# A change to a kernel

A Trainium2 kernel in Tile. Each change is traced through the code before it is run; then its result is given, and at the end why.

## The inputs

From the reference program:

~~~python
kernel_name = 'mk_prb_d1_jaxref_r4_c800f6'
_drawn_inputs = setup_inputs
def setup_inputs(seed: int=0):
    np.random.seed(seed)
    _w = jnp.asarray
    def _L0_attn_setup():
        import jax, jax.numpy as jnp
        import numpy as np
        B, S, D = (2, 512, 256)
        N_HEADS, N_KV_HEADS = (16, 4)
        HEAD_DIM = D // N_HEADS
        KV_GROUPS = N_HEADS // N_KV_HEADS
        ROPE_BASE = 10000.0
        def _apply_rope(t, cos, sin):
            t1, t2 = jnp.split(t, 2, axis=-1)
            return jnp.concatenate([t1 * cos - t2 * sin, t1 * sin + t2 * cos], axis=-1)
        key = jax.random.key(seed)
        ks = jax.random.split(key, 5)
        s = 0.02
        return {'x': jax.random.normal(ks[0], (B, S, D), dtype=jnp.float32), 'wq': jax.random.normal(ks[1], (D, D), dtype=jnp.float32) * s, 'wk': jax.random.normal(ks[2], (D, N_KV_HEADS * HEAD_DIM), dtype=jnp.float32) * s, 'wv': jax.random.normal(ks[3], (D, N_KV_HEADS * HEAD_DIM), dtype=jnp.float32) * s, 'wo': jax.random.normal(ks[4], (D, D), dtype=jnp.float32) * s}
    _L0_attn_in = _L0_attn_setup()
    def _L0_ffn_setup():
        import jax, jax.numpy as jnp
        import numpy as np
        B, N, D = (4, 512, 256)
        SPARSITY = 0.01
        key = jax.random.key(seed)
        k1, k2, k3 = jax.random.split(key, 3)
        x = jax.random.normal(k1, (B, N, D), dtype=jnp.float32)
        spatial = jax.random.normal(k2, (D, D), dtype=jnp.float32) * 0.02
        freq = jnp.fft.fft(spatial, axis=-1)
        k = int(D * SPARSITY)
        mag = jnp.abs(freq)
        kth = jax.lax.top_k(mag, k)[0][:, -1:]
        w_sparse = jnp.where(mag >= kth, freq, 0.0 + 0j)
        bias = jax.random.normal(k3, (D,), dtype=jnp.float32) * 0.01
        return {'x': x, 'w_freq_real': jnp.real(w_sparse).astype(jnp.float32), 'w_freq_imag': jnp.imag(w_sparse).astype(jnp.float32), 'bias': bias}
    _L0_ffn_in = _L0_ffn_setup()
    _d = {'L0_attn_x': _L0_attn_in['x'], 'L0_attn_wq': _L0_attn_in['wq'], 'L0_attn_wk': _L0_attn_in['wk'], 'L0_attn_wv': _L0_attn_in['wv'], 'L0_attn_wo': _L0_attn_in['wo'], 'L0_ffn_w_freq_real': _L0_ffn_in['w_freq_real'], 'L0_ffn_w_freq_imag': _L0_ffn_in['w_freq_imag'], 'L0_ffn_bias': _L0_ffn_in['bias']}
    _x0 = _d['L0_attn_x']
    _d['L0_attn_x'] = jax.random.normal(jax.random.fold_in(jax.random.key(seed), 1), (2, 2048, 256), dtype=_x0.dtype)
    del _x0
    return _d
def setup_inputs(seed=0):
    import zlib
    import numpy as np
    out = dict(_drawn_inputs(seed))
    spreads = {}
    factors = {'L0_attn_wq': 8.0,
     'L0_attn_wk': 8.0,
     'L0_attn_wv': 8.0,
     'L0_attn_wo': 8.0,
     'L0_ffn_bias': 27.383}
    for name, (base, spread) in spreads.items():
        noise = np.random.default_rng([zlib.crc32(name.encode()), seed]).standard_normal(out[name].shape)
        drawn = base * np.exp(spread * noise) if base else spread * noise
        out[name] = jnp.asarray(drawn.astype(out[name].dtype))
    for name, factor in factors.items():
        out[name] = (out[name] * factor).astype(out[name].dtype)
    return out
~~~

## The kernel

This version passes the check below. Lines that stand in the diff are not repeated here, as marked.

~~~python
from contextlib import ExitStack
import numpy as np
import concourse.bass as bass
import concourse.tile as tile
from concourse import mybir
from concourse.masks import make_identity
from concourse._compat import with_exitstack
F32 = mybir.dt.float32
BF16 = mybir.dt.bfloat16
AF = mybir.ActivationFunctionType
ALU = mybir.AluOpType
AX = mybir.AxisListType
PSUM = bass.MemoryType.PSUM
P = 128
EPS = 1e-5
NEG = -1e30
@with_exitstack
def tile_attn_plus_spectral_ffn(
    ctx: ExitStack,
    tc: tile.TileContext,
    x: bass.AP,
    wq: bass.AP,
    wk: bass.AP,
    wv: bass.AP,
    wo: bass.AP,
    w_re: bass.AP,
    w_im: bass.AP,
    bias: bass.AP,
    rope: bass.AP,
    dft: bass.AP,
# ... lines 31 to 37 stand in the diff
    NH = D // DH
    NG = NH // NKV
    KVD = NKV * DH
    QD = 32
# ... lines 42 to 83 stand in the diff
    nc.vector.tensor_copy(ident_h, ident)
    masks = []
    for name, sign in (("mask", 1), ("mask_t", -1)):
        m = const.tile([P, P], BF16, tag=name, name=name)
        nc.gpsimd.memset(m, 0.0)
        nc.gpsimd.affine_select(
            out=m, in_=m, pattern=[[-sign, P]], compare_op=ALU.is_ge, fill=NEG, base=0,
            channel_multiplier=sign,
        )
        masks.append(m)
# ... lines 94 to 147 stand in the diff
                        ps, w[:, c, cols], f[:, c, :],
# ... lines 149 to 364 stand in the diff
]
def _rope_table(s, half):
    freq = np.float32(1.0) / np.float32(10000.0) ** (
        np.arange(half, dtype=np.float32) / np.float32(half)
    )
    ang = (np.arange(s, dtype=np.float32)[:, None] * freq[None, :]).astype(np.float64)
    t = np.stack([np.cos(ang), np.sin(ang), -np.sin(ang)], axis=1).astype(np.float32)
    return np.ascontiguousarray(t.reshape(s // P, P, 3 * half).transpose(1, 0, 2)).reshape(P, -1)
def _dft_table(d):
    k = np.outer(np.arange(d), np.arange(d)) % d
    ang = 2.0 * np.pi * k / d
    return np.stack([np.cos(ang), np.sin(ang)]).astype(np.float32)
def kernel(**inputs):
    import concourse.bacc as _bacc
    from concourse.bass_utils import run_bass_kernel_spmd as _run
    nc = _bacc.Bacc("TRN2", target_bir_lowering=False, num_devices=1)
    arrays, args = {}, []
    def give(name, a):
        a = np.ascontiguousarray(a)
        arrays[name] = a
        args.append(nc.dram_tensor(name, a.shape, mybir.dt.from_np(a.dtype), kind="ExternalInput").ap())
    for name in _INS:
        give(f"in_{name}_dram", inputs[name])
    b, s, d = inputs["L0_attn_x"].shape
    give("rope_dram", _rope_table(s, 8))
    give("dft_dram", _dft_table(d))
    args.append(nc.dram_tensor("out_0_dram", (b, s, d), F32, kind="ExternalOutput").ap())
    with tile.TileContext(nc) as tc:
        tile_attn_plus_spectral_ffn(tc, *args)
    r = _run(nc, [arrays], core_ids=[0])
    return r.results[0]["out_0_dram"]
~~~

## The check

Each version is built for the chip and then run in the instruction-level simulator with its race detector on. The run must end, and the outputs must be finite and agree with the reference within bounds. A version can fail by a data race, a semaphore race, a deadlock, NaN or inf, wrong values, a read of memory that it has not written, or a refusal by the build. The simulator fills memory that was never written with NaN and refuses most reads of bytes that still belong to an earlier tile. Tile gives a tile its slot at its first write; tiles of one tag take their slots in the order in which the code first writes them, while other ready work may be reordered; a deadlock over slots is found when the kernel is built. The race detector takes semaphore waits and drains, with what follows from them, as order. Queue order serves between TensorE's matmuls and transposes, except in the row-tile case below; on another engine it does not order a compute instruction's write after an earlier compute instruction's read, whatever the distance. It also counts as data races, when nothing orders them, two engines on one PSUM bank and 32-partition quadrant, reads included; two matmuls from different row tiles of one tiling mode into one bank and quadrant; and two Pool instructions in which different Q7 cores both read or both write the same 16 partitions, the cores being counted from each operand's start partition. A wait on an engine's compute instruction covers its earlier compute instructions. Most reads of SBUF or PSUM bytes last written under another tensor's name are refused, padding included.

## Change 1, to the kernel above

~~~diff
--- before.py
+++ after.py
@@ -31,7 +31,8 @@
     out: bass.AP,
 ):
     nc = tc.nc
-    B, S, D = x.shape
+    _, S, D = x.shape
+    B = x.shape[0]
     DH = 16
     HALF = DH // 2
     NKV = wk.shape[1] // DH
@@ -42,42 +43,55 @@
     SB = 512
     NI = SB // P
     NJ = S // SB
-    NBLK = B * NJ
     NK = D // P
     SCALE = DH ** -0.5
-    NQK = NH + NKV
+    NC = NK + 1
+    HP = P // 2
+    QPART = "hhmhmlm"
+    KPART = "hmhlmhl"
+    KC = DH * len(QPART)
+    KA = KC + 3
+    blocks = [(b, j) for j in range(NJ) for b in range(B)]
+    NB = len(blocks)
+    at_block = {bj: n for n, bj in enumerate(blocks)}
     const = ctx.enter_context(tc.tile_pool(name="const", bufs=1))
-    work = ctx.enter_context(tc.tile_pool(name="work", bufs=3))
-    esp = ctx.enter_context(tc.tile_pool(name="es", bufs=6))
+    work = ctx.enter_context(tc.tile_pool(name="work", bufs=1))
+    ps_st = ctx.enter_context(tc.tile_pool(name="ps_st", bufs=3, space=PSUM))
     ps_s = ctx.enter_context(tc.tile_pool(name="ps_s", bufs=2, space=PSUM))
     ps_av = ctx.enter_context(tc.tile_pool(name="ps_av", bufs=1, space=PSUM))
-    ps_m = ctx.enter_context(tc.tile_pool(name="ps_m", bufs=3, space=PSUM))
-    def bank(name):
-        return ps_m.tile([P, 512], F32, tag="m", name=name)
-    xb = [const.tile([P, NI, D], F32, tag=f"x{n}", name=f"x{n}") for n in range(NBLK)]
-    for n in range(NBLK):
-        b, j = divmod(n, NJ)
-        nc.sync.dma_start(
-            out=xb[n], in_=x[b, j * SB : (j + 1) * SB, :].rearrange("(i p) d -> p i d", p=P)
-        )
-    wqkv = const.tile([P, NK, D + 2 * KVD], F32, name="wqkv")
-    at = 0
-    for w in (wq, wk, wv):
-        nc.scalar.dma_start(
-            out=wqkv[:, :, at : at + w.shape[1]], in_=w.rearrange("(c p) n -> p c n", p=P)
-        )
-        at += w.shape[1]
+    def pair_bank(name, dt=F32):
+        return ps_s.tile([P, 2, SB * 4 // mybir.dt.size(dt)], dt, tag="s", name=name)
+    order = ctx.enter_context(tc.manual_schedule())
+    def block_rows(n):
+        b, j = blocks[n]
+        return x[b, j * SB : (j + 1) * SB, :].rearrange("(i p) d -> p i d", p=P)
+    xt = {}
+    def load_x(n):
+        xt[n] = work.tile([P, NI, D], F32, tag="xt", bufs=2, name=f"xt{n}")
+        nc.sync.dma_start(out=xt[n], in_=block_rows(n))
+    load_x(0)
+    wq_sb = const.tile([P, NK, D], F32, name="wq_sb")
+    nc.scalar.dma_start(out=wq_sb, in_=wq.rearrange("(c p) n -> p c n", p=P))
+    wk_sb = const.tile([P, NK, KVD], F32, name="wk_sb")
+    nc.scalar.dma_start(out=wk_sb, in_=wk.rearrange("(c p) n -> p c n", p=P))
+    wv_sb = const.tile([P, NK, KVD], F32, name="wv_sb")
+    nc.scalar.dma_start(out=wv_sb, in_=wv.rearrange("(c p) n -> p c n", p=P))
     trig = const.tile([P, S // P, 3, HALF], F32, name="trig")
     nc.scalar.dma_start(out=trig, in_=rope.rearrange("p (t k d) -> p t k d", k=3, d=HALF))
+    xs = {}
+    load_x(1)
+    xs[1] = xt[1]
+    for n in range(2, NB):
+        xs[n] = work.tile([P, NI, D], F32, tag="es", bufs=6, name=f"xs{n}")
+        nc.sync.dma_start(out=xs[n], in_=block_rows(n))
     wo_sb = const.tile([P, NK, D], F32, name="wo_sb")
-    wre = const.tile([P, NK, D], F32, name="wre")
-    wim = const.tile([P, NK, D], F32, name="wim")
-    dc = const.tile([P, NK, D], F32, name="dc")
-    ds_ = const.tile([P, NK, D], F32, name="ds")
-    for t, src in ((wre, w_re), (wim, w_im), (dc, dft[0]), (ds_, dft[1]), (wo_sb, wo)):
-        nc.gpsimd.dma_start(out=t, in_=src.rearrange("(c p) n -> p c n", p=P))
     bias_sb = const.tile([P, D], F32, name="bias_sb")
     nc.gpsimd.dma_start(out=bias_sb, in_=bias.partition_broadcast(P))
+    nc.gpsimd.dma_start(out=wo_sb, in_=wo.rearrange("(c p) n -> p c n", p=P))
+    spec = {}
+    for name, src in (("wre", w_re), ("wim", w_im), ("dc", dft[0]), ("ds", dft[1])):
+        spec[name] = work.tile([P, NK, D], F32, tag="attT", bufs=4, name=name)
+        nc.gpsimd.dma_start(out=spec[name], in_=src.rearrange("(c p) n -> p c n", p=P))
     ident = const.tile([P, P], F32, name="ident")
     make_identity(nc, ident)
     ident_h = const.tile([P, P], BF16, name="ident_h")
@@ -94,54 +108,77 @@
     mask, mask_t = masks
     eps = const.tile([P, 1], F32, name="eps")
     nc.vector.memset(eps, EPS)
-    qkp = []
-    for i in range(NI):
-        t = const.tile([P, NQK, QD], F32, tag=f"qkp{i}", name=f"qkp{i}")
-        nc.vector.memset(t, 0.0)
-        nc.vector.memset(t[:, NH:NQK, DH : DH + 1], 1.0)
-        qkp.append(t)
-    mean = {}
-    rstd = {}
-    def row_stats(lo, hi):
-        m = (hi - lo) * NI
-        mv = const.tile([P, m, 2], F32, tag=f"mv{lo}", name=f"mv{lo}")
-        for n in range(lo, hi):
+    rstd, shift = {}, {}
+    def row_stats(blks, tiles):
+        m = len(blks) * NI
+        mv = const.tile([P, m, 2], F32, tag=f"mv{blks[0]}", name=f"mv{blks[0]}")
+        for k, n in enumerate(blks):
             for i in range(NI):
-                st = work.tile([P, 6], F32, tag="bn", name=f"bn{n}_{i}")
-                nc.vector.bn_stats(st, xb[n][:, i, :])
-                nc.vector.bn_aggr(mv[:, (n - lo) * NI + i, :], st)
-        sd = const.tile([P, m], F32, tag=f"sd{lo}", name=f"sd{lo}")
+                st = work.tile([P, 6], F32, tag="bn", bufs=3, name=f"bn{n}_{i}")
+                nc.vector.bn_stats(st, tiles[n][:, i, :])
+                nc.vector.bn_aggr(mv[:, k * NI + i, :], st)
+        sd = const.tile([P, m], F32, tag=f"sd{blks[0]}", name=f"sd{blks[0]}")
         nc.scalar.activation(sd, mv[:, :, 1], AF.Sqrt, bias=eps)
-        rs = const.tile([P, m], F32, tag=f"rs{lo}", name=f"rs{lo}")
+        rs = const.tile([P, m], F32, tag=f"rs{blks[0]}", name=f"rs{blks[0]}")
         nc.vector.reciprocal(rs, sd)
-        for n in range(lo, hi):
+        sh = const.tile([P, m], F32, tag=f"sh{blks[0]}", name=f"sh{blks[0]}")
+        nc.vector.scalar_tensor_tensor(sh, mv[:, :, 0], -1.0, rs, ALU.mult, ALU.mult)
+        for k, n in enumerate(blks):
             for i in range(NI):
-                at = (n - lo) * NI + i
-                mean[n, i] = mv[:, at, 0:1]
+                at = k * NI + i
                 rstd[n, i] = rs[:, at : at + 1]
+                shift[n, i] = sh[:, at : at + 1]
+    wp = const.tile([P, NK, NC, P], F32, name="wp")
+    def order_weights():
+        for f in range(2):
+            cols = slice(f * HP, (f + 1) * HP)
+            for k in range(NK):
+                nc.vector.tensor_copy(
+                    wp[:, k, 0:NK, cols].rearrange("p c (e h) -> p c e h", h=NKV),
+                    wq_sb[:, k, :].rearrange("p (c f h e) -> p f c e h", c=NK, f=2, h=NKV)[:, f],
+                )
+            nc.vector.tensor_copy(
+                wp[:, :, NK, cols].rearrange("p k (e h) -> p k e h", h=NKV),
+                wk_sb.rearrange("p k (h e) -> p k e h", h=NKV),
+            )
+    cs = const.tile([P, NJ, 2, SB], F32, name="cs")
+    def rotary_table(j):
+        ex = work.tile([P, NI, 2, P], F32, tag="raw", name=f"trx{j}")
+        for f in range(2):
+            for a, e, k in ((0, 0, 0), (0, 1, 0), (1, 0, 2), (1, 1, 1)):
+                at = f * HP + e * QD
+                nc.vector.tensor_copy(
+                    ex[:, :, a, at : at + QD].rearrange("p i (d h) -> p i d h", h=NKV),
+                    trig[:, j * NI : (j + 1) * NI, k, :]
+                    .unsqueeze(3)
+                    .to_broadcast([P, NI, HALF, NKV]),
+                )
+        ps = pair_bank(f"ps_tr{j}")
+        for i in range(NI):
+            for a in range(2):
+                nc.tensor.transpose(ps[:, a, i * P : (i + 1) * P], ex[:, i, a, :], ident)
+        nc.scalar.copy(cs[:, j, :, :], ps)
     mff = const.tile([P, NK, D], F32, name="mff")
     def spectral_matrix():
-        neg_s = const.tile([P, NK, D], F32, name="neg_s")
+        wre, wim, dc, ds_ = (spec[k] for k in ("wre", "wim", "dc", "ds"))
+        neg_s = work.tile([P, NK, D], F32, tag="den", bufs=2, name="neg_s")
+        at_ = work.tile([P, NK, D], F32, tag="den", bufs=2, name="at_")
+        et_ = work.tile([P, NK, D], F32, tag="avs", bufs=2, name="et_")
         nc.gpsimd.tensor_scalar(neg_s, ds_, -1.0, None, ALU.mult)
-        at_ = const.tile([P, NK, D], F32, name="at_")
-        et_ = const.tile([P, NK, D], F32, name="et_")
-        for o in range(NK):
+        pieces = []
+        def left(o, dst, parts):
             cols = slice(o * P, (o + 1) * P)
-            for dst, parts in (
-                (at_, ((wre, dc), (wim, ds_))),
-                (et_, ((wim, dc), (wre, neg_s))),
-            ):
-                ps = bank("ps_ff")[:, :D]
-                for a, (w, f) in enumerate(parts):
-                    for c in range(NK):
-                        nc.tensor.matmul(
-                            ps, w[:, c, cols], f[:, c, :],
-                            start=(a == 0 and c == 0), stop=(a == 1 and c == NK - 1),
-                        )
-                nc.scalar.mul(dst[:, o, :], ps, 1.0 / D)
-        for r in range(NK):
+            ps = pair_bank(f"ps_ff{o}")[:, 0, :D]
+            for a, (w, f) in enumerate(parts):
+                for c in range(NK):
+                    nc.tensor.matmul(
+                        ps, w[:, c, cols], f[:, c, :],
+                        start=(a == 0 and c == 0), stop=(a == 1 and c == NK - 1),
+                    )
+            nc.scalar.mul(dst[:, o, :], ps, 1.0 / D)
+        def right(r):
             cols = slice(r * P, (r + 1) * P)
-            ps = bank("ps_mff")[:, :D]
+            ps = pair_bank(f"ps_mff{r}")[:, 0, :D]
             for a, (w, f) in enumerate(((at_, dc), (et_, neg_s))):
                 for c in range(NK):
                     nc.tensor.matmul(
@@ -149,216 +186,309 @@
                         start=(a == 0 and c == 0), stop=(a == 1 and c == NK - 1),
                     )
             nc.scalar.copy(mff[:, r, :], ps)
-    kT, va, xnT, qT = {}, {}, {}, {}
-    def stage_a(n):
-        b, j = divmod(n, NJ)
-        kT[n] = const.tile([P, SB], F32, tag=f"kT{n}", name=f"kT{n}")
-        va[n] = const.tile([P, NI, NKV, QD], F32, tag=f"va{n}", name=f"va{n}")
-        xnT[n] = work.tile([P, NK, SB], F32, tag="xnT", name=f"xnT{n}")
-        qT[n] = work.tile([P, NG, SB], F32, tag="qT", name=f"qT{n}")
-        nc.gpsimd.memset(va[n], 1.0)
-        q1 = {}
-        def project(i):
-            rows = slice(i * P, (i + 1) * P)
-            xn = work.tile([P, D], F32, tag="xn", name=f"xn{n}_{i}")
-            nc.vector.tensor_scalar(
-                xn, xb[n][:, i, :], mean[n, i], rstd[n, i], ALU.subtract, ALU.mult
-            )
-            tp = bank(f"tpx{n}_{i}")
+        for o in range(NK):
+            pieces.append(lambda o=o: left(o, at_, ((wre, dc), (wim, ds_))))
+            pieces.append(lambda o=o: left(o, et_, ((wim, dc), (wre, neg_s))))
+        for r in range(NK):
+            pieces.append(lambda r=r: right(r))
+        return pieces
+    xnT, va, kst, qst = {}, {}, {}, {}
+    def project(n):
+        b, j = blocks[n]
+        eng = nc.vector if n < 2 else nc.gpsimd
+        t = {}
+        def norm():
+            t["xn"] = xt[n]
+            for i in range(NI):
+                eng.tensor_scalar(
+                    t["xn"][:, i, :], xt[n][:, i, :], rstd[n, i], shift[n, i], ALU.mult, ALU.add
+                )
+            va[n] = const.tile([P, NI, NKV, QD], F32, tag=f"va{n}", name=f"va{n}")
+            nc.gpsimd.memset(va[n], 1.0)
+            kst[n] = const.tile([P, NKV, SB], BF16, tag=f"kst{n}", name=f"kst{n}")
+            nc.gpsimd.memset(kst[n][96:P, :, :], 1.0)
+            for g in range(NG):
+                qst[n, g] = work.tile([P, NKV, SB], BF16, tag="qst", bufs=8, name=f"qst{n}_{g}")
+        def transpose_x():
+            xnT[n] = work.tile([P, NK, SB], F32, tag="xnT", bufs=3, name=f"xnT{n}")
+            ps = pair_bank(f"ps_x{n}")
             for c in range(NK):
-                nc.tensor.transpose(tp[:, c * P : (c + 1) * P], xn[:, c * P : (c + 1) * P], ident)
-            nc.scalar.copy(
-                xnT[n][:, :, rows], tp[:, : NK * P].rearrange("p (c s) -> p c s", c=NK)
-            )
-            pj = bank(f"pj{n}_{i}")
-            nw = D + 2 * KVD
-            for c in range(NK):
-                nc.tensor.matmul(
-                    pj[:, :nw], xnT[n][:, c, rows], wqkv[:, c, :],
-                    start=(c == 0), stop=(c == NK - 1),
-                )
-            nc.scalar.copy(
-                va[n][:, i, :, 0:DH],
-                pj[:, D + KVD : nw].rearrange("p (h d) -> p h d", d=DH),
-            )
-            t = j * NI + i
-            def tr(which, reps):
-                return trig[:, t, which : which + 1, :].to_broadcast([P, reps, HALF])
-            ra = work.tile([P, NQK, 2, HALF], F32, tag="ra", name=f"ra{n}_{i}")
-            rb = work.tile([P, NQK, 2, HALF], F32, tag="rb", name=f"rb{n}_{i}")
-            qk = pj[:, : D + KVD].rearrange("p (h e d) -> p h e d", e=2, d=HALF)
-            nc.vector.tensor_tensor(
-                ra.rearrange("p h e d -> p (h e) d"),
-                pj[:, : D + KVD].rearrange("p (m d) -> p m d", d=HALF),
-                tr(0, 2 * NQK), ALU.mult,
-            )
-            nc.vector.tensor_tensor(rb[:, :, 0, :], qk[:, :, 1, :], tr(2, NQK), ALU.mult)
-            nc.vector.tensor_tensor(rb[:, :, 1, :], qk[:, :, 0, :], tr(1, NQK), ALU.mult)
-            nc.gpsimd.tensor_tensor(
-                qkp[i][:, :, 0:DH],
-                ra.rearrange("p h e d -> p h (e d)"),
-                rb.rearrange("p h e d -> p h (e d)"),
-                ALU.add,
-            )
-            tk = bank(f"tk{n}_{i}")
-            nc.tensor.transpose(
-                tk[:, :P], qkp[i][:, NH:NQK, :].rearrange("p h d -> p (h d)"), ident
-            )
-            nc.vector.tensor_copy(kT[n][:, rows], tk[:, :P])
-            tq = bank(f"tq{n}_{i}")
-            transpose_q(tq, i)
-            q1[i] = work.tile([P, NG, P], F32, tag="q1", name=f"q1_{n}_{i}")
-            nc.scalar.copy(q1[i].rearrange("p g s -> p (g s)"), tq)
-        def transpose_q(ps, i):
-            for g in range(NG):
-                nc.tensor.transpose(
-                    ps[:, g * P : (g + 1) * P],
-                    qkp[i][:, g * NKV : (g + 1) * NKV, :].rearrange("p h d -> p (h d)"),
-                    ident,
-                )
-        mx = {}
-        def row_max(i, g, c):
-            if i not in mx:
-                mx[i] = work.tile([P, NH, NJ], F32, tag="mx", name=f"mx{n}_{i}")
-            wd = SB if c < j else (i + 1) * P
-            for h in range(NKV):
-                rows = slice(QD * h, QD * h + DH)
-                ps = bank(f"sm{n}_{i}_{g}_{c}_{h}")
-                nc.tensor.matmul(
-                    ps[:, :wd], q1[i][rows, g, :], kT[n - j + c][rows, :wd],
-                    start=True, stop=(c < j),
-                )
-                if c == j:
-                    nc.tensor.matmul(
-                        ps[:, wd - P : wd], ident_h, mask, start=False, stop=True
-                    )
-                nc.vector.tensor_reduce(
-                    mx[i][:, g * NKV + h, c : c + 1], ps[:, :wd], AX.X, ALU.max
-                )
-        def finish(i):
-            nc.vector.tensor_reduce(
-                qkp[i][:, 0:NH, DH : DH + 1], mx[i][:, :, : j + 1], AX.X, ALU.max, negate=True
-            )
-            tq = bank(f"tr{n}_{i}")
-            transpose_q(tq, i)
-            nc.scalar.copy(
-                qT[n][:, :, i * P : (i + 1) * P], tq.rearrange("p (g s) -> p g s", g=NG)
-            )
-        units = []
-        for i in range(NI):
-            units.append(lambda i=i: project(i))
-            for g in range(NG):
-                for c in range(j + 1):
-                    units.append(lambda i=i, g=g, c=c: row_max(i, g, c))
-            units.append(lambda i=i: finish(i))
-        units.append(
-            lambda: nc.gpsimd.tensor_tensor(
-                xb[n], xb[n], bias_sb.unsqueeze(1).to_broadcast([P, NI, D]), ALU.add
-            )
-        )
-        return units
-    def stage_b(n):
-        b, j = divmod(n, NJ)
-        nt = (j + 1) * NI
-        att = work.tile([P, NI, D], F32, tag="att", bufs=2, name=f"att{n}")
-        units = []
-        def group(g):
-            av = []
-            es = {}
-            def scores(t):
-                lo = max(0, t - j * NI) * P
-                kb, kc = kT[n - j + t // NI], (t % NI) * P
-                for pr in range(NKV // 2):
-                    ps = ps_s.tile([P, 2, SB], F32, tag="s", name=f"s{n}_{g}_{t}_{pr}")
-                    for e in range(2):
-                        h = 2 * pr + e
-                        rows = slice(QD * h, QD * h + DH + 1)
-                        nc.tensor.matmul(
-                            ps[:, e, lo:], kb[rows, kc : kc + P], qT[n][rows, g, lo:],
-                            start=True, stop=(t < j * NI),
-                        )
-                        if t >= j * NI:
-                            nc.tensor.matmul(
-                                ps[:, e, lo : lo + P], ident_h, mask_t, start=False, stop=True
-                            )
-                    et = esp.tile([P, 2, SB], F32, tag="es", name=f"es{n}_{g}_{t}_{pr}")
-                    nc.scalar.activation(et[:, :, lo:], ps[:, :, lo:], AF.Exp, scale=SCALE)
-                    es[t, pr] = et
-            def values(t):
-                if t == 0:
-                    av.append(ps_av.tile([P, SB], F32, tag="av", name=f"av{n}_{g}"))
-                lo = max(0, t - j * NI) * P
-                for h in range(NKV):
-                    nc.tensor.matmul(
-                        av[0][QD * h : QD * (h + 1), lo:],
-                        va[n - j + t // NI][:, t % NI, h, :],
-                        es[t, h // 2][:, h % 2, lo:],
-                        start=(t == 0), stop=(t == nt - 1),
-                    )
-            def normalize():
-                av_sb = work.tile([P, SB], F32, tag="av_sb", bufs=2, name=f"avs{n}_{g}")
-                nc.vector.tensor_copy(av_sb, av[0])
-                tp = bank(f"tpa{n}_{g}")
                 for i in range(NI):
                     nc.tensor.transpose(
-                        tp[:, i * P : (i + 1) * P], av_sb[:, i * P : (i + 1) * P], ident
+                        ps[:, c, i * P : (i + 1) * P], t["xn"][:, i, c * P : (c + 1) * P], ident
                     )
-                heads = tp.rearrange("p (i h d) -> p i h d", i=NI, d=QD)
-                rec = work.tile([P, NI, NKV], F32, tag="rec", bufs=2, name=f"rec{n}_{g}")
-                nc.vector.reciprocal(rec, heads[:, :, :, DH])
-                nc.vector.tensor_tensor(
-                    att[:, :, g * KVD : (g + 1) * KVD].rearrange("p i (h d) -> p i h d", d=DH),
-                    heads[:, :, :, 0:DH],
-                    rec.unsqueeze(3).to_broadcast([P, NI, NKV, DH]),
-                    ALU.mult,
+            nc.scalar.copy(xnT[n], ps)
+        def features(ps, c):
+            for k in range(NK):
+                nc.tensor.matmul(
+                    ps, wp[:, k, c, :], xnT[n][:, k, :], start=(k == 0), stop=(k == NK - 1)
                 )
-            def step(t):
-                if t < nt:
-                    scores(t)
-                if t > 0:
-                    values(t - 1)
-            for t in range(nt + 1):
-                units.append(lambda t=t: step(t))
-            units.append(normalize)
-        def output(i):
-            rows = slice(i * P, (i + 1) * P)
-            tp = bank(f"tpo{n}_{i}")
-            for c in range(NK):
+        def proj_q(c):
+            if c == 0:
+                t["raw"] = work.tile([P, NC, SB], F32, tag="raw", name=f"raw{n}")
+            ps = pair_bank(f"ps_q{n}_{c}")[:, 0, :]
+            features(ps, c)
+            nc.scalar.copy(t["raw"][:, c, :], ps)
+        def proj_k():
+            proj_q(NK)
+            t["sw"] = work.tile([P, NC, SB], F32, tag="sw", name=f"sw{n}")
+            for at in range(0, P, HP):
+                one, two = slice(at, at + QD), slice(at + QD, at + HP)
+                nc.sync.dma_start(out=t["sw"][one, :, :], in_=t["raw"][two, :, :])
+                nc.sync.dma_start(out=t["sw"][two, :, :], in_=t["raw"][one, :, :])
+        def proj_v():
+            ps = pair_bank(f"ps_v{n}")[:, 0, :]
+            pv = ps[:, : NI * KVD].rearrange("p (i n) -> p i n", i=NI)
+            for i in range(NI):
+                for k in range(NK):
+                    nc.tensor.matmul(
+                        pv[:, i, :], xnT[n][:, k, i * P : (i + 1) * P], wv_sb[:, k, :],
+                        start=(k == 0), stop=(k == NK - 1),
+                    )
+            nc.scalar.copy(va[n][:, :, :, 0:DH], pv.rearrange("p i (h d) -> p i h d", d=DH))
+        def table(a):
+            return cs[:, j, a, :].unsqueeze(1).to_broadcast([P, NC, SB])
+        def rot_a():
+            t["ra"] = work.tile([P, NC, SB], F32, tag="ra", name=f"ra{n}")
+            eng.tensor_tensor(t["ra"], t["raw"], table(0), ALU.mult)
+        def rot_b():
+            eng.tensor_tensor(t["sw"], t["sw"], table(1), ALU.mult)
+        def rot_c():
+            eng.tensor_tensor(t["raw"], t["ra"], t["sw"], ALU.add)
+        def stack(part):
+            src = t["part"][:, "hml".index(part), :, :]
+            for a in range(len(QPART)):
+                rows = slice(a * DH, (a + 1) * DH)
+                if KPART[a] == part:
+                    nc.sync.dma_start(out=kst[n][rows, :, :], in_=src[0:HP, NK, :])
+                for g in range(NG):
+                    if QPART[a] == part:
+                        at = g % 2 * HP
+                        nc.sync.dma_start(
+                            out=qst[n, g][rows, :, :], in_=src[at : at + HP, g // 2, :]
+                        )
+        def part_h():
+            t["part"] = work.tile([P, 3, NC, SB], BF16, tag="part", name=f"part{n}")
+            eng.tensor_copy(t["part"][:, 0], t["raw"])
+            stack("h")
+        def part_r():
+            eng.tensor_tensor(t["ra"], t["raw"], t["part"][:, 0], ALU.subtract)
+        def part_m():
+            eng.tensor_copy(t["part"][:, 1], t["ra"])
+            stack("m")
+        def part_l():
+            eng.tensor_tensor(t["part"][:, 2], t["ra"], t["part"][:, 1], ALU.subtract)
+            stack("l")
+        return [
+            norm, transpose_x, lambda: proj_q(0), lambda: proj_q(1), proj_k, proj_v, rot_a, rot_b, rot_c,
+            part_h, part_r, part_m, part_l,
+        ]
+    units = [(n, g) for n in range(NB) for g in range(NG)]
+    def maxima(n, g):
+        b, j = blocks[n]
+        t = {}
+        slots = []
+        def row_max(i, k, pr):
+            if "mx" not in t:
+                t["mx"] = work.tile([P, NI, NKV, NJ], F32, tag="mx", bufs=3, name=f"mx{n}_{g}")
+            wd = SB if k < j else (i + 1) * P
+            ps = pair_bank(f"sm{n}_{g}_{i}_{k}_{pr}")
+            for e in range(2):
+                h = 2 * pr + e
+                nc.tensor.matmul(
+                    ps[:, e, :wd],
+                    qst[n, g][0:KC, h, i * P : (i + 1) * P],
+                    kst[at_block[b, k]][0:KC, h, :wd],
+                    start=True, stop=(k < j),
+                )
+                if k == j:
+                    nc.tensor.matmul(
+                        ps[:, e, wd - P : wd], ident_h, mask, start=False, stop=True
+                    )
+            nc.vector.tensor_reduce(
+                t["mx"][:, i, 2 * pr : 2 * pr + 2, k], ps[:, :, :wd], AX.X, ALU.max
+            )
+        def parts():
+            nm = work.tile([P, NI, NKV], F32, tag="nm", bufs=2, name=f"nm{n}_{g}")
+            nc.vector.tensor_reduce(
+                nm, t["mx"][:, :, :, : j + 1], AX.X, ALU.max, negate=True
+            )
+            t["np"] = work.tile([P, NI, 3, NKV], BF16, tag="np", bufs=2, name=f"np{n}_{g}")
+            nc.vector.tensor_copy(t["np"][:, :, 0, :], nm)
+            nc.vector.tensor_tensor(nm, nm, t["np"][:, :, 0, :], ALU.subtract)
+            nc.vector.tensor_copy(t["np"][:, :, 1, :], nm)
+            nc.vector.tensor_tensor(t["np"][:, :, 2, :], nm, t["np"][:, :, 1, :], ALU.subtract)
+        def spread():
+            ps = pair_bank(f"ps_m{n}_{g}", BF16)
+            for i in range(NI):
                 nc.tensor.transpose(
-                    tp[:, c * P : (c + 1) * P], att[:, i, c * P : (c + 1) * P], ident
+                    ps[0 : 3 * NKV, 0, i * P : (i + 1) * P],
+                    t["np"][:, i, :, :].rearrange("p a h -> p (a h)"),
+                    ident_h,
                 )
-            attT = work.tile([P, NK * P], F32, tag="attT", bufs=2, name=f"attT{n}_{i}")
-            nc.vector.tensor_copy(attT, tp[:, : NK * P])
-            po = bank(f"po{n}_{i}")
-            pairs = [(xnT[n][:, c, rows], mff[:, c, :]) for c in range(NK)]
-            pairs += [(attT[:, c * P : (c + 1) * P], wo_sb[:, c, :]) for c in range(NK)]
-            for a, (lhs, rhs) in enumerate(pairs):
-                nc.tensor.matmul(
-                    po[:, :D], lhs, rhs, start=(a == 0), stop=(a == len(pairs) - 1)
-                )
-            o = work.tile([P, D], F32, tag="o", name=f"o{n}_{i}")
-            nc.vector.tensor_tensor(o, po[:, :D], xb[n][:, i, :], ALU.add)
-            nc.sync.dma_start(out=out[b, j * SB + i * P : j * SB + (i + 1) * P, :], in_=o)
-        for g in range(NG):
-            group(g)
+            mt = work.tile([3 * NKV, SB], BF16, tag="mt", bufs=2, name=f"mt{n}_{g}")
+            nc.scalar.copy(mt, ps[0 : 3 * NKV, 0, :SB])
+            nc.sync.dma_start(
+                out=qst[n, g][KC:KA, :, :],
+                in_=mt,
+            )
         for i in range(NI):
-            units.append(lambda i=i: output(i))
-        return units
-    def interleave(one, other):
-        done = 0
-        for a, unit in enumerate(one):
-            unit()
-            upto = (a + 1) * len(other) // len(one)
-            for u in other[done:upto]:
-                u()
-            done = upto
-    row_stats(0, 1)
-    for unit in stage_a(0):
-        unit()
-    row_stats(1, NBLK)
-    spectral_matrix()
-    for n in range(NBLK):
-        interleave(stage_b(n), stage_a(n + 1) if n + 1 < NBLK else [])
+            for k in range(j + 1):
+                for pr in range(NKV // 2):
+                    slots.append(lambda i=i, k=k, pr=pr: row_max(i, k, pr))
+        return slots, parts, spread
+    es, av = {}, {}
+    def scores(u, t, pr):
+        n, g = units[u]
+        b, j = blocks[n]
+        kb = kst[at_block[b, t // NI]]
+        kc = (t % NI) * P
+        lo = max(0, t - j * NI) * P
+        es[u, t, pr] = work.tile([P, 2, SB], F32, tag="es", bufs=6, name=f"es{u}_{t}_{pr}")
+        for e in range(2):
+            h = 2 * pr + e
+            ps = ps_st.tile([P, SB], F32, tag="st", name=f"st{u}_{t}_{h}")
+            nc.tensor.matmul(
+                ps[:, lo:], kb[0:KA, h, kc : kc + P], qst[n, g][0:KA, h, lo:],
+                start=True, stop=(t < j * NI),
+            )
+            if t >= j * NI:
+                nc.tensor.matmul(ps[:, lo : lo + P], ident_h, mask_t, start=False, stop=True)
+            nc.scalar.activation(es[u, t, pr][:, e, lo:], ps[:, lo:], AF.Exp, scale=SCALE)
+    def values(u, t):
+        n, g = units[u]
+        b, j = blocks[n]
+        nt = (j + 1) * NI
+        if t == 0:
+            av[u] = ps_av.tile([P, SB], F32, tag="av", name=f"av{u}")
+        lo = max(0, t - j * NI) * P
+        for h in range(NKV):
+            nc.tensor.matmul(
+                av[u][QD * h : QD * (h + 1), lo:],
+                va[at_block[b, t // NI]][:, t % NI, h, :],
+                es[u, t, h // 2][:, h % 2, lo:],
+                start=(t == 0), stop=(t == nt - 1),
+            )
+    attT, den = {}, {}
+    def gather(u):
+        n, g = units[u]
+        c, half = divmod(g * KVD, P)
+        if half == 0:
+            attT[n, c] = work.tile([P, SB], F32, tag="attT", bufs=4, name=f"attT{n}_{c}")
+            den[n, c] = work.tile([P, SB], F32, tag="den", bufs=2, name=f"den{n}_{c}")
+        sb = work.tile([P, SB], F32, tag="avs", bufs=2, name=f"avs{u}")
+        nc.scalar.copy(sb, av[u])
+        for h in range(NKV):
+            rows = slice(half + h * DH, half + (h + 1) * DH)
+            at = h * QD
+            nc.sync.dma_start(out=attT[n, c][rows, :], in_=sb[at : at + DH, :])
+            nc.sync.dma_start(out=den[n, c][rows, :], in_=sb[at + DH : at + QD, :])
+    def divide(n, c):
+        nc.vector.reciprocal(den[n, c], den[n, c])
+        nc.gpsimd.tensor_tensor(attT[n, c], attT[n, c], den[n, c], ALU.mult)
+    xr = {}
+    def residual(n, r):
+        b, j = blocks[n]
+        xr[n, r] = work.tile([P, 2, D], F32, tag="xr", bufs=3, name=f"xr{n}_{r}")
+        at = j * SB + 2 * r * P
+        nc.sync.dma_start(
+            out=xr[n, r], in_=x[b, at : at + 2 * P, :].rearrange("(i p) d -> p i d", p=P)
+        )
+        nc.gpsimd.tensor_tensor(
+            xr[n, r], xr[n, r], bias_sb.unsqueeze(1).to_broadcast([P, 2, D]), ALU.add
+        )
+    def output(n, i):
+        b, j = blocks[n]
+        r, e = divmod(i, 2)
+        po = pair_bank(f"po{n}_{i}")[:, 0, :D]
+        cols = slice(i * P, (i + 1) * P)
+        pairs = [(xnT[n][:, c, cols], mff[:, c, :]) for c in range(NK)]
+        pairs += [(attT[n, c][:, cols], wo_sb[:, c, :]) for c in range(NK)]
+        for a, (lhs, rhs) in enumerate(pairs):
+            nc.tensor.matmul(po, lhs, rhs, start=(a == 0), stop=(a == len(pairs) - 1))
+        nc.vector.tensor_tensor(xr[n, r][:, e, :], po, xr[n, r][:, e, :], ALU.add)
+        if e == 1:
+            at = j * SB + 2 * r * P
+            nc.sync.dma_start(
+                out=out[b, at : at + 2 * P, :].rearrange("(i p) d -> p i d", p=P), in_=xr[n, r]
+            )
+    LEAD = 1.3
+    LAG = 2
+    steps = [(u, t) for u, (n, g) in enumerate(units) for t in range((blocks[n][1] + 1) * NI)]
+    first = {}
+    for at, (u, t) in enumerate(steps):
+        first.setdefault(u, at)
+    first[len(units)] = len(steps)
+    todo = {}
+    def when(at, what):
+        todo.setdefault(at, []).append(what)
+    def step_at(units_done):
+        u = min(max(units_done, 0.0), float(len(units)))
+        k = min(int(u), len(units) - 1)
+        return first[k] + (u - k) * (first[k + 1] - first[k])
+    made = [maxima(n, g) for n, g in units]
+    a_list, a_upto = [], [0]
+    for u, (slots, parts, spread) in enumerate(made):
+        for k, s in enumerate(slots):
+            a_list.append(s)
+            if u and k == 3:
+                a_list.append(made[u - 1][2])
+        a_list.append(parts)
+        a_upto.append(len(a_list))
+    a_list.append(made[-1][2])
+    a_upto[-1] = len(a_list)
+    def a_target(units_done):
+        u = min(units_done, float(len(units)))
+        k = min(int(u), len(units) - 1)
+        return int(a_upto[k] + (u - k) * (a_upto[k + 1] - a_upto[k]))
+    row_stats([0], xt)
+    order_weights()
+    rotary_table(0)
+    pieces = project(0)
+    for piece in pieces[:6] + spectral_matrix() + pieces[6:]:
+        piece()
+    row_stats(list(range(1, NB)), xs)
+    for n in range(1, NB):
+        lo = max(0.0, step_at(NG * n - LEAD - 3.2))
+        hi = max(lo + 4.0, step_at(NG * n - LEAD - 0.4))
+        pieces = project(n)
+        for k, piece in enumerate(pieces):
+            when(int(lo + (hi - lo) * k / len(pieces)), piece)
+        if n + 1 < NB:
+            when(int(lo + (hi - lo) * 2 / len(pieces)), lambda n=n: load_x(n + 1))
+        if n % B == 0:
+            when(int(max(0, lo - 3)), lambda j=n // B: rotary_table(j))
+    for u, (n, g) in enumerate(units):
+        end = first[u + 1]
+        when(end + LAG - 1, lambda u=u: gather(u))
+        if (g + 1) * KVD % P == 0:
+            when(end + LAG + 2, lambda n=n, c=g * KVD // P: divide(n, c))
+        if g == NG - 1:
+            for r in range(NI // 2):
+                when(end + LAG + r, lambda n=n, r=r: residual(n, r))
+            for i in range(NI):
+                when(end + LAG + 4 + i, lambda n=n, i=i: output(n, i))
+    done = 0
+    def run_a(upto):
+        nonlocal done
+        while done < upto:
+            a_list[done]()
+            done += 1
+    run_a(a_target(LEAD))
+    last = max(max(todo), len(steps) + LAG)
+    for at in range(last + 1):
+        if at < len(steps):
+            u, t = steps[at]
+            frac = u + (t + 1) / (first[u + 1] - first[u])
+            upto = a_target(frac + LEAD)
+            scores(u, t, 0)
+        if 0 <= at - LAG < len(steps):
+            values(*steps[at - LAG])
+        if at < len(steps):
+            scores(u, t, 1)
+            run_a(upto)
+        for what in todo.get(at, []):
+            what()
 _INS = [
     "L0_attn_x", "L0_attn_wq", "L0_attn_wk", "L0_attn_wv", "L0_attn_wo",
     "L0_ffn_w_freq_real", "L0_ffn_w_freq_imag", "L0_ffn_bias",
~~~

### Trace

1. The diff, hunk by hunk.
 - Shapes: `B` is taken from `x.shape[0]`. New `KC = 112`, `KA = 115`; `blocks` runs j outer and b inner, NB = 8.
 - Pools: `work` drops to bufs=1 with a count per tag. PSUM pools are `st` (3), `s` (2, two banks each) and `av` (1). `manual_schedule` is entered.
 - Loads: x goes into tags `xt` and `es`, spectral weights into `attT`, and wq/wk/wv are separate.
 - Statistics: `shift` replaces `mean`. New `wp`, `cs`, `mff`; spectral scratch shares `den` and `avs`.
 - `project(n)`: fills `xnT`, `va`, `kst`, `qst`, with bf16 parts spread by DMA to rows 0..111.
 - `maxima`: row maxima, three bf16 parts, and `spread`, which writes `qst` rows 112..114.
 - `scores`/`values`/`gather`/`divide`/`residual`/`output`: `scores` and `values` are now indexed by unit u and step t, `gather` by unit u, the others by block n.
 - Driver: `LEAD = 1.3`, `LAG = 2`, `a_list`, `a_target`, `todo`.

2. PSUM space. `st` takes 3 banks, `s` takes 2 × 2 and `av` takes 1: eight banks, all that a partition has. The bf16 form of `pair_bank` is [P, 2, 1024] at 2 bytes, also 4 KiB. It fits.

3. SBUF space, in bytes per partition, is near the limit.
 - const: wq 2048, wk 512, wv 512, trig 1536, wo 2048, bias 1024, idents 768, masks 512, eps about 32, statistics about 736, wp 3072, cs 16384, mff 2048, va 8×2048 = 16384, kst 8×4096 = 32768. Sum 80384.
 - work: xt 8192, es 24576, attT 8192, bn 96, raw 6144, den 4096, avs 4096, xnT 12288, qst 32768, sw 6144, ra 6144, part 9216, mx 768, nm 128, np 192, mt 2048, xr 6144. Sum 131232.
 - Total 211616. The Trainium skill's SBUF page leaves 224 KiB less a 16 KiB descriptor scratch, about 208 KiB. It fits with about 1,200 to spare.

4. Do slots reused in one tag block under the fixed order?
 - `es`: xs2..xs7 fill six slots, and their last readers are `row_stats(list(range(1, NB)), xs)`, issued before any `scores`.
 - `raw`: `rotary_table(1)` is set for step 14 − 3 = 11. Project(1) has lo = 0 and hi = step_at(2.3) = 9.2, so its last piece is at int(9.2·12/13) = 8. For n = 4, lo = 60 and the table is at 57, while project(3) ends by 50.
 - `qst`: project(2) starts stacking near step 21, and the scores of units 0..3 end at step 15.
 - No cycle is found among these.

5. Layout of the stacked rows. `wp` columns of each half are `(e h)`, so partition e·4+h holds element e of head h. `kst[n][rows, :, :]` walks 16 rows × 4 heads in the same order, so the elements correspond. `mt` is [12, 512] with partition a·4+h, and `qst[n, g][KC:KA, :, :]` is [3, 4, 512] in order a, h. Whether the builder takes the unequal ranks is not shown on the printed lines, so nothing is concluded from it.

6. Who writes each row of `qst[0, 0]`? `stack` writes rows a·16..a·16+15 for a = 0..6, which is 0..111. Rows 112..114 come only from `spread`: `out=qst[n, g][KC:KA, :, :]`. The memset `nc.gpsimd.memset(kst[n][96:P, :, :], 1.0)` covers the key side only; no memset covers `qst`. The reader is `qst[n, g][0:KA, h, lo:]` in `scores`, 115 rows. Is `spread(0)` written into the program before `scores(0, 0, ·)`?

7. Build `a_list` by hand. Unit 0 has j = 0, so the slots number NI·1·2 = 8, then `parts`: indices 0..8 and `a_upto[1] = 9`. Unit 1 appends s0..s3 at 9..12. At `if u and k == 3` it appends `made[0][2]`, the spread of unit 0, at index 13. Slots s4..s7 take 14..17 and `parts` 18, so `a_upto[2] = 19`.

8. Run the driver. `run_a(a_target(LEAD))`: u = 1.3, k = 1, int(9 + 0.3·10) = 12. Items 0..11 are issued, ending with s2 of unit 1. Index 13 is not issued.
 At at = 0: u = 0, t = 0, frac = 0.25, and `upto = a_target(1.55)` = int(9 + 5.5) = 14. That would include index 13, but the order in the loop is `scores(u, t, 0)`, then `values`, then `scores(u, t, 1)`, and only then `run_a(upto)`. All four heads' score matmuls of t = 0 are therefore issued before `spread(0)`.

9. Could Tile order the read after that write? Dependencies are recorded as the code is traced: the later DMA into rows 112..114 becomes a write after the read, not a producer of it. The read has no producer for those rows. `qst0_0` is in the first of eight fresh slots, so no earlier tile left data there. The matmul at t = 0 takes three rows never written, against key rows 112..114 equal to 1.0, and every score column of the tile would take NaN and pass through `Exp` into `av`.

10. Other units. Before step (u, 0), `done` equals a_target(u + 1.3). For u = 1..6 the following unit has 10 items, so 3 are issued and the spread is the fifth: the same fault. For u = 7 the next unit has 16 slots and 18 items, int(5.4) = 5, which just includes it. Longer units also do. The fault is confined to j = 0 units, but unit 0 meets it at once.

11. Remaining places. `values` runs LAG = 2 steps after `scores`, so `es` is written in time. `gather` is at end + 1, where that step's `values` call, issued earlier in the loop body, is the unit's last. `divide` at end + 4 precedes `output` at end + 6. The transpose output at partitions 0..11 is read by ScalarE as a whole. `nc.gpsimd` operands in `project` and `divide` are all SBUF.

12. Weighing. Space closes and no slot cycle was found. The read of `qst[0, 0]` rows 112..114 ahead of its only writer is fixed by program order and met on every schedule, at the first score matmul. It is a read of never-written memory; if the simulator reports it only by its fill, the symptom would be NaN. The forecast is a refusal for the unwritten read.

Verdict before the run: it reads memory that it has not written, or goes out of bounds (chance of passing: 4 in 100).

### Result

The version read memory that it had not written, or went out of bounds.

~~~text
RuntimeError: Attempt to read data for sbuf tensor qst0_0_186 (id: 46) accessed memory that's partially uninitialized
~~~

## Trying a fix

Steps 6 to 10 found this fault: `qst0_0` in the message is `qst[0, 0]`, read over 115 rows before `spread` writes rows 112 to 114. A repair must put each `spread` within the items already issued. Moving its place in `a_list` does that and leaves `LEAD`, which also times `project`, alone.

~~~diff
--- before.py
+++ after.py
@@ -432,5 +432,5 @@
         for k, s in enumerate(slots):
             a_list.append(s)
-            if u and k == 3:
+            if u and k == 0:
                 a_list.append(made[u - 1][2])
         a_list.append(parts)
~~~

The spread of unit 0 moves to index 10, inside the 12 items issued before the loop. For later units it is the second item of the next unit; even where rounding turns 0.3 of 10 items into two, it is included. No space total changes. The memset of `kst[n][96:P, :, :]` on Pool remains a risk: its cores are counted from partition 96, after a full-height memset. The early read could have hidden a race there. Chance of passing: 66 in 100.

The patched version passed the check.

The pass confirms that the early read was the fault and shows no race at the memset on Pool that the forecast feared; the patched version was not run on a chip. The patch cures the fault by placing the writer first. It gives up distance between `parts` and `spread`: one `row_max` call instead of four. By the count, `LEAD = 1.5` would also serve, since `int(9 + 0.5 * 10)` = 14, but it shifts `project` and was not tried.

## Why change 1 failed

The check's rule decides: a matmul's read must find every byte of its operand written, and a write traced after the read cannot be its producer. Before the change, `qkp` was zeroed whole, `finish` put the negated maximum into it and transposed it into `qT`, and `stage_a` of each block was complete before its `stage_b` began: a plain loop ran it for block 0, and `interleave` for the others.

A chip would be harmed: by the code, the t = 0 scores of units 0 to 6 would add leftover bytes in place of the negated maxima, while later t use the true ones. Not run.

The trace in hindsight. Steps 6 to 10 decided it, with the single writer, its index and the count of items issued. Those counts hold in exact arithmetic, as do the 211616 bytes of step 3 and the unit 7 case in step 10. A false statement, without effect: step 1 says "New `wp`, `cs`, `mff`", but `mff` stands unchanged as context in the diff. The message settles that the read is refused outright rather than showing as NaN. The first run reached the simulator, so the space of step 3, the slot order of step 4 and the unequal ranks left open in step 5 did not stop the build. The patched version then passed the whole check, so the stacked order of step 5 and the places of step 11 held too. Step 4 rests on `manual_schedule` keeping the traced order, which no printed line defines; step 9 does not need it, since a write traced after the read is ordered behind it on any schedule.

To carry over. When a hand-made schedule issues the writer of some rows of a tile from a list with a fractional lead, count the writer's index against the items issued before the first reader, for every kind of unit and first of all for the first unit and the shortest ones.
